# A change to a kernel

A Trainium2 kernel in raw Bass. Each change is traced through the code before it is run; then its result is given, and at the end why.

## The inputs

From the reference program:

~~~python
kernel_name = 'mk_adaln_ffn_d1_seqx_r8_e2fd5d'
~~~

The reference program's inputs, by name, type and shape:

~~~text
x: float32 [8, 128, 512]
itok_B_2_6: int32 [8]
L0_cond_W_gate: float32 [1376, 512]
L0_cond_W_up: float32 [1376, 512]
L0_cond_W_down: float32 [512, 1376]
L0_cond_A_gate: float32 [1, 16, 16, 512]
L0_cond_B_gate: float32 [1, 16, 1376, 16]
L0_cond_A_up: float32 [1, 16, 16, 512]
L0_cond_B_up: float32 [1, 16, 1376, 16]
L0_cond_A_down: float32 [1, 16, 16, 1376]
L0_cond_B_down: float32 [1, 16, 512, 16]
L0_ffn_w_gate: float32 [1376, 512]
L0_ffn_w_up: float32 [1376, 512]
L0_ffn_w_down: float32 [512, 1376]
~~~

## The kernel

This version passes the check below. Parts that the changes do not touch are left out, as marked.

~~~python
import concourse.bass as bass
from concourse import mybir
from contextlib import ExitStack
P = 128
B = 8
TOK = B * P
HALF = 512
H = 512
KH = H // P
F = 1376
KF = 11
FT = F - (KF - 1) * P
R = 16
NLORA = 16
BLK = 32
QMAX = 65535.0
MAGIC = 12582912.0
BG = F // R
BD = H // P
FLAT = F * H // P
QC = 16 * BLK
QT = FLAT - (KF - 1) * QC
STAGES = 5
GATE, GATED, UP, PROD = 1, 2, 3, 4
def cond_ffn_kernel(nc, x, idx, wg, wu, wd, a_g, b_g, a_u, b_u, a_d, b_d, vg, vu, vd, out):
# ... lines 26 to 32 stand in the diff
        for n in shape[1:]:
            size *= n
        size = (size + 31) // 32 * 32
        if at is None:
            at = (top[0] + 31) // 32 * 32
            top[0] = at + size
        return nc.alloc_sbuf_tensor_at(name, shape, dt, offset=at), at, at + size
    def new(name, shape, dt=f32):
        return place(name, shape, dt)[0]
    ident = new("ident", [P, P])
    mask = new("mask", [P, B])
    ids = new("ids", [1, B], i32)
    hi_stat = new("hi_stat", [P, STAGES, 2 * KF + 1])
    lo_stat = new("lo_stat", [P, STAGES, 2 * KF + 1])
    rng = new("rng", [P, STAGES, 2])
# ... lines 48 to 57 stand in the diff
    raw = new("raw", [P, 2, H])
    wT_hi = [new(f"wT_hi{s}", [P, KH + 1, P], f32r) for s in range(2)]
    wT_lo = [new(f"wT_lo{s}", [P, KH + 1, P], f32r) for s in range(2)]
    wrow = new("wrow", [P, F])
# ... lines 62 to 67 stand in the diff
    for s in range(2):
        t, _, e = place(f"wdT_hi{s}", [P, KF + 1, P], f32r, e)
        wdT_hi.append(t)
        t, _, e = place(f"wdT_lo{s}", [P, KF + 1, P], f32r, e)
        wdT_lo.append(t)
    e = max(e, e1)
    adT_hi, _, e = place("adT_hi", [P, KF, P], f32r, e)
    adT_lo, _, e = place("adT_lo", [P, KF, P], f32r, e)
    bdT, _, e = place("bdT", [P, H], f32, e)
    w3_hi, _, e3 = place("w3_hi", [P, KF, H], f32r, m_at)
    w3_lo, _, e3 = place("w3_lo", [P, KF, H], f32r, e3)
# ... lines 79 to 89 stand in the diff
    sig_int, _, _ = place("sig_int", [P, 2, TOK], mybir.dt.uint16, c_at + 2 * TOK * 4)
    x_res, _, e = place("x_res", [P, 2, H], f32, c_at + 2 * TOK * 4)
    y_out, _, _ = place("y_out", [P, 2, H], f32, e)
    a_at = top[0]
    act_hi, _, e = place("act_hi", [P, KF, TOK], f32r, a_at)
    act_lo, _, a_end = place("act_lo", [P, KF, TOK], f32r, e)
    top[0] = a_end
    x_nat, _, e = place("x_nat", [P, B, H], f32, a_at)
    a_nat, _, e = place("a_nat", [P, 2, H], f32, e)
    b_nat, _, e = place("b_nat", [P, 2, B, R * R], f32, e)
    bd_nat, _, e = place("bd_nat", [P, B, BD * R], f32, e)
    b_rows, _, e = place("b_rows", [P, 2, R, B * R], f32, e)
    bd_rows, _, e = place("bd_rows", [P, BD, B * R], f32, e)
    aT_hi, _, e = place("aT_hi", [P, 2, KH, P], f32r, e)
    aT_lo, _, e = place("aT_lo", [P, 2, KH, P], f32r, e)
    G, _, e = place("G", [P, KF, TOK], f32, a_at)
    U, _, _ = place("U", [P, KF, TOK], f32, e)
    o_hi, o_lo, e = [], [], xT_at
    for s in range(2):
        t, _, e = place(f"o_hi{s}", [P, KF, P], f32r, e)
        o_hi.append(t)
        t, _, e = place(f"o_lo{s}", [P, KF, P], f32r, e)
        o_lo.append(t)
    o_y, _, e = place("o_y", [P, KF, P], f32, e)
    td_hi, _, e2 = place("td_hi", [P, TOK], f32r, xT_at)
    td_lo, _, _ = place("td_lo", [P, TOK], f32r, e2)
    assert e <= xT_end and top[0] <= nc.sbuf_usable_end, (e, xT_end, top[0], nc.sbuf_usable_end)
    ctx = ExitStack()
    with ctx:
        def sem(name):
            return ctx.enter_context(nc.semaphore(name))
        bank = [ctx.enter_context(nc.psum_tensor(f"bank{i}", [P, HALF], f32)) for i in range(8)]
# ... lines 122 to 127 left out
        wrow_in = sem("wrow_in")
# ... lines 129 to 133 left out
        t_hi_done, t_lo_done = sem("t_hi_done"), sem("t_lo_done")
        tr_done = sem("tr_done")
        w_hi, w_lo = sem("w_hi"), sem("w_lo")
# ... lines 137 to 147 stand in the diff
        out_free = sem("out_free")
# ... lines 149 to 155 stand in the diff
        gy, gn, gs, gk, gq = sem("gy"), sem("gn"), sem("gs"), sem("gk"), sem("gq")
        q_ranged = sem("q_ranged")
        ry, rn = sem("ry"), sem("rn")
# ... lines 159 to 162 left out
        stored = [sem(f"stored{i}") for i in range(2)]
        block = ctx.enter_context(nc.Block())
        COND_UNITS = 2 * KF
# ... lines 166 to 174 stand in the diff
        def _(sp):
            sp.dma_start(ids[0:1, :], idx.rearrange("(a n) -> a n", a=1)).then_inc(ids_in, 16)
            for h in range(2):
# ... lines 178 to 182 left out
            for b in range(B):
                i = lora(b)
                for m, a in enumerate((a_g, a_u)):
                    sp.dma_start(a_nat[b * R:(b + 1) * R, m, :], a[0, ds(i, 1), :, :].rearrange("a r h -> (a r) h")).then_inc(a_in, 16)
            for s, w in enumerate((wg, wu)):
                sp.dma_start(raw[:, s, :], w[0:P, :]).then_inc(raw_in[s], 16)
            for b in range(B):
                i = lora(b)
                for m, bb in enumerate((b_g, b_u)):
                    sp.dma_start(b_nat[0:BG, m, b, :], bb[0, ds(i, 1), :, :].rearrange("a (p j) r -> p (a j r)", p=BG)).then_inc(b_in[m], 16)
# ... lines 193 to 199 stand in the diff
                sp.dma_start(ad_nat[b * R:(b + 1) * R, :], a_d[0, ds(i, 1), :, :].rearrange("a r h -> (a r) h")).then_inc(ad_in, 16)
            sp.dma_start(wrow[:, :], wd[0:P, :]).then_inc(wrow_in, 16)
            def raw_load(s, rows, n, last):
                sp.wait_ge(tr_done, last)
                sp.dma_start(raw[0:n, s, :], rows).then_inc(raw_in[s], 16)
# ... lines 205 to 229 stand in the diff
            with sp.Fori(0, KH - 1) as t:
# ... lines 231 to 242 stand in the diff
            raw_load(1, s_rows[1][0:P, :], P, F1U + KF - 1)
            raw_load(0, s_rows[1][P:2 * P, :], P, F1U + KF)
            with sp.Fori(0, (KF - 3) // 2) as i:
                for s in range(2):
                    raw_load(1 - s, s_rows[1][ds(i * 2 * P + (2 + s) * P, P), :], P, F2U + 2 * i + s + 1)
# ... lines 248 to 251 left out
            def store(i, s):
                sp.wait_ge(o_sum, 2 * i + s + 3)
                sp.dma_start(out_rows[ds(i * 2 * P + s * P, P), :], y_out[:, s, :]).then_inc(stored[s], 16)
            with sp.Fori(0, B // 2 - 1) as i:
                for s in range(2):
                    store(i, s)
                    sp.dma_start(x_res[:, s, :], x_rows[ds(i * 2 * P + (2 + s) * P, P), :]).then_inc(res_in[s], 16)
# ... lines 259 to 263 left out
        def _(pool):
            nc.gpsimd.memset(hi_stat[:, :, :], 0.0).then_inc(const_ready, 1)
            nc.gpsimd.memset(lo_stat[:, :, :], 0.0).then_inc(const_ready, 1)
            nc.gpsimd.memset(ident[:, :], 0.0).then_inc(const_ready, 1)
# ... lines 268 to 274 left out
            nc.gpsimd.affine_select(out=mask[:, :], in_=mask[:, :], compare_op=ALU.is_ge, fill=0.0, base=R - 1,
                                    pattern=[[R, B]], channel_multiplier=-1).then_inc(const_ready, 1)
            def by_block(t, inv, n):
# ... lines 278 to 285 stand in the diff
            scaled(KF - 1, QT)
# ... lines 287 to 310 stand in the diff
                    n += 1
            return ins
        ALL_K = [(k, P) for k in range(KF - 1)] + [(KF - 1, FT)]
        def half(h):
            return slice(h * HALF, (h + 1) * HALF)
        @block.tensor
        def _(pe):
# ... lines 318 to 332 left out
            def weights_T(s, u, n=P):
                pe.wait_ge(raw_in[s], (u // 2 + 1) * 16 if isinstance(u, int) else u * 8 + (16 - 8 * s))
                for k in range(KH):
                    ins = nc.tensor.transpose(bank[s][:, k * P:k * P + n], raw[0:n, s, k * P:(k + 1) * P], ident[0:n, 0:n])
                ins.then_inc(tr_done, 1)
# ... lines 338 to 351 left out
            for g in range(9):
# ... lines 353 to 356 left out
                for t in range(4):
                    if m < 2:
                        ins = nc.tensor.transpose(bank[6 + g % 2][:, t * BG:(t + 1) * BG],
                                                  b_rows[0:BG, m, 4 * q + t, :], ident[0:BG, 0:BG])
# ... lines 361 to 367 stand in the diff
                    pe.wait_ge((g_free, u_free)[s], 2 * j + h + 1)
                    product(bank[2 + 2 * s + h][0:n, :], [(k, P) for k in range(KH + 1)], n,
# ... lines 370 to 375 stand in the diff
            with pe.Fori(0, KF - 2) as j:
# ... lines 377 to 387 stand in the diff
                    pe.wait_ge(grp_lo, G_ - 1)
                for k, rows in ALL_K[4 * g:4 * g + 4]:
# ... lines 390 to 422 stand in the diff
                    else:
                        pe.wait_ge(out_free, 2 * k0 + h - 1)
# ... lines 425 to 432 stand in the diff
                    if whole_input and h == 1:
                        pe.wait_ge(nq_lo, whole_input)
                    pe.wait_ge(out_free, 2 * u - 35 + h)
# ... lines 436 to 457 stand in the diff
            weights_T(1, F2U)
            inner_unit(F2U - 1, 0, FT)
            weights_T(0, F2U + 1)
            with pe.Fori(0, (KF - 3) // 2) as i:
# ... lines 462 to 468 left out
            pe.wait_ge(grp_hi, 3 * (2 * KH + 1))
            pe.wait_ge(grp_lo, 3 * (2 * KH + 1))
# ... lines 471 to 478 left out
        def rows_of(k0, k1):
            full = min(k1, KF - 1)
            return [(k0, full, P)] + ([(KF - 1, KF, FT)] if k1 == KF else [])
        @block.scalar
        def _(act):
            copy = ACT.Copy
            for g in range(8):
                act.wait_ge(pro_ps, g + 1)
                nc.scalar.activation(xT_hi[:, g % 4, half(g // 4)], bank[g][:, :], copy).then_inc(xt_hi, 1)
            for m in range(2):
                act.wait_ge(pro_ps, 9 + m)
                nc.scalar.activation(aT_hi[:, m, :, :], bank[m][:, :].rearrange("p (k n) -> p k n", k=KH), copy).then_inc(at_hi, 1)
            def t_split(i):
                act.wait_ge((g_free, u_free)[i // 2], i % 2 + 1)
                nc.scalar.activation(t_hi[:, i // 2, half(i % 2)], s_tmp[:, i % 2, :], copy).then_inc(t_hi_done, 1)
            def weights_hi(s, u, n=P, lora=None):
                if lora is not None:
                    nc.scalar.activation(wT_hi[s][:, KH, 0:n], lora, copy)
                act.wait_ge(tr_done, u + 1)
                nc.scalar.activation(wT_hi[s][:, 0:KH, 0:n], bank[s][:, :].rearrange("p (k n) -> p k n", k=KH)[:, :, 0:n],
                                     copy).then_inc(w_hi, 1)
# ... lines 500 to 503 left out
            for g in range(8):
                act.wait_ge(pro_ps, 15 + g)
                nc.scalar.activation(bT[:, g // 4, :].rearrange("p (f j) -> p j f", j=R)[:, 4 * (g % 4):4 * (g % 4) + 4, :],
                                     bank[6 + g % 2][:, 0:4 * BG].rearrange("p (j f) -> p j f", j=4), copy).then_inc(bt_done, 1)
                if g == 3:
                    act.wait_ge(bt_done, 4)
                    weights_hi(0, 0, lora=bT[:, 0, 0:P])
            act.wait_ge(bt_done, 8)
            weights_hi(1, 1, lora=bT[:, 1, 0:P])
# ... lines 513 to 539 stand in the diff
                    return (adT_hi if hi else adT_lo)[:, :, :]
# ... lines 541 to 547 stand in the diff
                dst = group_dst(G_, True)
                if g == 2 and 0 <= t < KH:
                    nc.scalar.activation(dst[:, KF, :], bdT[:, t * P:(t + 1) * P], copy)
                act.wait_ge(grp_ps, G_ + 1)
                src = bank[6 + G_ % 2][:, :].rearrange("p (k n) -> p k n", n=P)
# ... lines 553 to 560 stand in the diff
            for t in range(1, KH):
                for g in range(3):
# ... lines 563 to 581 stand in the diff
                    scaled(cT[:, k, half(h)], cT[:, k, half(h)], 0).then_inc(nq_y, 1)
                if h == 0:
                    act.wait_ge(x_mm, 2 * KH + 2)
                for k in range(KH):
                    act.wait_ge(nq_n, 4 * h + k + 1)
                    nc.scalar.activation(xT_hi[:, k, half(h)], cT[:, k, half(h)], copy).then_inc(nq_hi, 1)
# ... lines 588 to 602 stand in the diff
            act.wait_ge(inv_ready, GATE + 1)
            act.wait_ge(pad_ready, 2)
            def gate_scaled(t):
# ... lines 606 to 608 left out
            for t in range(KF):
                for c in CHAIN[t]:
# ... lines 611 to 617 left out
                    nc.scalar.activation(sig_int[:, c % 2, :], sig[:, c % 2, :], copy, scale=65536.0).then_inc(gk, 1)
# ... lines 619 to 628 left out
            act.wait_ge(mm_done, 2 * (F2U + KF))
            with act.Fori(0, B // 2) as i:
                for s in range(2):
                    act.wait_ge(olo, 2 * i + s + 1)
                    scaled(o_y[:, :, :], G[:, :, ds(i * 2 * P + s * P, P)], PROD).then_inc(oy, 1)
                    act.wait_ge(on, 2 * i + s + 1)
                    act.wait_ge(o_sum, 2 * i + s + 1)
                    nc.scalar.activation(o_hi[s][:, :, :], o_y[:, :, :], copy).then_inc(ohi, 1)
        @block.vector
        def _(dve):
# ... lines 639 to 643 left out
            def low(out, whole, hi):
                return nc.vector.tensor_tensor(out, whole, hi.bitcast(f32), ALU.subtract)
            for g in range(8):
                dve.wait_ge(xt_hi, g + 1)
                low(xT_lo[:, g % 4, half(g // 4)], bank[g][:, :], xT_hi[:, g % 4, half(g // 4)]).then_inc(xt_lo, 1)
            for m in range(2):
                dve.wait_ge(at_hi, m + 1)
                low(aT_lo[:, m, :, :], bank[m][:, :].rearrange("p (k n) -> p k n", k=KH), aT_hi[:, m, :, :]).then_inc(at_lo, 1)
# ... lines 652 to 654 left out
            def t_masked(i):
# ... lines 656 to 660 left out
                masked(s_tmp[:, h, :], bank[2 + i][:, :], h).then_inc((g_free, u_free)[m], 1)
                dve.wait_ge(t_hi_done, i + 1)
                low(t_lo[:, m, half(h)], s_tmp[:, h, :], t_hi[:, m, half(h)]).then_inc((t_lo_done, alo_done)[m], 1)
# ... lines 664 to 676 left out
            def weights_lo(s, u, n=P, lora=None):
                dve.wait_ge(w_hi, u + 1)
                if lora is not None:
                    low(wT_lo[s][:, KH, 0:n], lora, wT_hi[s][:, KH, 0:n])
                low(wT_lo[s][:, 0:KH, 0:n], bank[s][:, :].rearrange("p (k n) -> p k n", k=KH)[:, :, 0:n],
                    wT_hi[s][:, 0:KH, 0:n]).then_inc(w_lo, 1)
            weights_lo(0, 0, lora=bT[:, 0, 0:P])
            weights_lo(1, 1, lora=bT[:, 1, 0:P])
            def scales(parts, stepped, j, done):
                def small(k, ins):
                    ins.then_inc(stepped, 1)
                    dve.wait_ge(stepped, 6 * j + k)
                for t, amax, _, _, _ in parts:
                    ins = nc.vector.tensor_reduce(amax, t.rearrange("p (a b) -> p a b", b=BLK), AX.X, ALU.max,
                                                  apply_absolute_value=True)
                small(1, ins)
                for _, amax, scale, _, _ in parts:
                    ins = nc.vector.tensor_scalar(scale, amax, 1.0 / 7.0, None, ALU.mult)
                small(2, ins)
                for _, amax, scale, _, tmp in parts:
                    ins = nc.vector.scalar_tensor_tensor(tmp, scale, -8.0, amax, ALU.mult, ALU.add)
                small(3, ins)
                for _, _, scale, _, tmp in parts:
                    ins = nc.vector.tensor_tensor(tmp, tmp, scale, ALU.add)
                small(4, ins)
                for _, _, scale, _, tmp in parts:
                    ins = nc.vector.scalar_tensor_tensor(scale, tmp, 1.0 / 7.0, scale, ALU.mult, ALU.add)
                small(5, ins)
                for _, _, scale, _, _ in parts:
                    ins = nc.vector.tensor_scalar(scale, scale, 1e-12, None, ALU.max)
                small(6, ins)
                for _, _, scale, inv, _ in parts:
# ... lines 709 to 752 stand in the diff
                    return (adT_hi if hi else adT_lo)[:, :, :]
                return (wdT_hi if hi else wdT_lo)[t % 2][:, :, :]
            def group_lo(G_):
                g, t = G_ % 3, G_ // 3 - 1
                dve.wait_ge(grp_hi, G_ + 1)
                dst, hi = group_dst(G_, False), group_dst(G_, True)
                if g == 2 and 0 <= t < KH:
                    low(dst[:, KF, :], bdT[:, t * P:(t + 1) * P], hi[:, KF, :])
                src = bank[6 + G_ % 2][:, :].rearrange("p (k n) -> p k n", n=P)
# ... lines 762 to 769 stand in the diff
                dve.wait_ge(td_hi_done, h + 1)
                low(td_lo[:, half(h)], s_tmp[:, h, :], td_hi[:, half(h)]).then_inc(td_lo_done, 1)
# ... lines 772 to 778 stand in the diff
                    for g in range(3):
                        group_lo(3 * t + 6 + g)
# ... lines 781 to 787 stand in the diff
                    evacuate(cT[:, t, half(h)], bank[2 + 2 * ((t + 1) % 2) + h][:, :], 0, slice(c, c + 1))
            def local_range(n):
                step(nc.vector.tensor_reduce(rng[:, n, 0:1], hi_stat[:, n, :], AX.X, ALU.max))
                nc.vector.tensor_reduce(rng[:, n, 1:2], lo_stat[:, n, :], AX.X, ALU.min, negate=True).then_inc(rng_ready, 1)
            def range_scalars(n):
# ... lines 793 to 799 left out
                nc.vector.tensor_tensor(col(INVP), col(INV), a, ALU.mult).then_inc(inv_ready, 1)
# ... lines 801 to 805 left out
            dve.wait_ge(out_free, 2 * KH + 4)
            local_range(0)
            range_scalars(0)
            for h in range(2):
                for k in range(KH):
                    dve.wait_ge(nq_y, 4 * h + k + 1)
                    integers(cT[:, k, half(h)], 0).then_inc(nq_n, 1)
                for k in range(KH):
                    dve.wait_ge(nq_hi, 4 * h + k + 1)
                    low(xT_lo[:, k, half(h)], cT[:, k, half(h)], xT_hi[:, k, half(h)]).then_inc(nq_lo, 1)
            nc.vector.tensor_copy(alpha[:, GATE:GATE + 1], sc[:, 0, S_:S_ + 1])
            nc.vector.tensor_copy(alpha[:, UP:UP + 1], sc[:, 0, S_:S_ + 1])
            def inner_half(dst, i, u, s, t, h, n=P):
# ... lines 819 to 846 stand in the diff
            for h in range(2):
                inner_half(G, GATE, F2U - 2, 1, KF - 2, h)
            weights_lo(1, F2U)
# ... lines 850 to 852 left out
            dve.wait_ge(out_free, 2 * (F2U - 17) + 2)
# ... lines 854 to 859 left out
            def gate_chain(c):
# ... lines 861 to 863 left out
                nc.vector.tensor_tensor_reduce(out=G[:, c, :], in0=G[:, c, :], in1=sig_int[:, c % 2, :], scale=1.0, scalar=0.0,
                                               op0=ALU.mult, op1=ALU.max, accum_out=hi_stat[:, GATED, c:c + 1]).then_inc(gq, 1)
# ... lines 866 to 885 left out
            dve.wait_ge(out_free, 2 * (F2U + KF - 17) + 2)
# ... lines 887 to 896 left out
            for t in range(KF):
# ... lines 898 to 900 left out
                nc.vector.tensor_tensor_reduce(out=G[:, t, :], in0=G[:, t, :], in1=U[:, t, :], scale=1.0, scalar=0.0,
                                               op0=ALU.mult, op1=ALU.max, accum_out=hi_stat[:, PROD, t:t + 1]).then_inc(ep, 1)
# ... lines 903 to 907 left out
            def operand(i, s):
# ... lines 909 to 911 left out
                low(o_lo[s][:, :, :], o_y[:, :, :], o_hi[s][:, :, :]).then_inc(olo, 1)
            def finish(i, s):
# ... lines 914 to 917 left out
                nc.vector.scalar_tensor_tensor(y_out[:, s, :], bank[2 + s][:, :], sc[:, PROD, S_:S_ + 1], x_res[:, s, :],
                                               ALU.mult, ALU.add).then_inc(o_sum, 1)
# ... lines 920 to 952 left out
~~~

## The check

Each version is built for the chip and then run in the instruction-level simulator with its race detector on. The run must end, and the outputs must be finite and agree with the reference within bounds. A version can fail by a data race, a semaphore race, a deadlock, NaN or inf, wrong values, a read of memory that it has not written, or a refusal by the build. The simulator fills memory that was never written with NaN and refuses most reads of bytes that still belong to an earlier tile. The race detector takes semaphore waits and drains, with what follows from them, as order. Queue order serves between TensorE's matmuls and transposes, except in the row-tile case below; on another engine it does not order a compute instruction's write after an earlier compute instruction's read, whatever the distance. It also counts as data races, when nothing orders them, two engines on one PSUM bank and 32-partition quadrant, reads included; two matmuls from different row tiles of one tiling mode into one bank and quadrant; and two Pool instructions in which different Q7 cores both read or both write the same 16 partitions, the cores being counted from each operand's start partition. A wait on an engine's compute instruction covers its earlier compute instructions. Most reads of SBUF or PSUM bytes last written under another tensor's name are refused, padding included.

## Change 1, to the kernel above

~~~diff
--- before.py
+++ after.py
@@ -26,7 +26,7 @@
     f32, f32r, i32 = mybir.dt.float32, mybir.dt.float32r, mybir.dt.int32
     ALU, ACT, AX = mybir.AluOpType, mybir.ActivationFunctionType, mybir.AxisListType
     ds = bass.ds
-    scratch = [nc.dram_tensor(f"quantised_{n}", [F * H], f32, kind="Internal").ap() for n in ("gate", "up")]
+    scratch = [nc.dram_tensor(f"quantised_{n}", [F * H], f32, kind="Internal").ap() for n in ("gate", "up", "down")]
     top = [(nc.sbuf_base + 31) // 32 * 32]
     def place(name, shape, dt, at=None):
         size = 4
@@ -48,10 +48,6 @@
     all_rng = new("all_rng", [P, STAGES, 2])
     sc = new("sc", [P, STAGES, 6])
     alpha = new("alpha", [P, STAGES])
-    d_amax = new("d_amax", [P, F // BLK])
-    d_scale = new("d_scale", [P, F // BLK])
-    d_inv = new("d_inv", [P, F // BLK])
-    d_tmp = new("d_tmp", [P, F // BLK])
     xT_hi = new("xT_hi", [P, KH, TOK], f32r)
     xT_lo, _, xT_end = place("xT_lo", [P, KH, TOK], f32r)
     xT_at = xT_end - 2 * KH * TOK * 4
@@ -62,6 +58,7 @@
     ad_nat = new("ad_nat", [P, F])
     m_at = top[0]
     bT, _, e = place("bT", [P, 2, F], f32, m_at)
+    e = max(e, m_at + 2 * (KF + 1) * P * 4)
     t_hi, _, e = place("t_hi", [P, 2, TOK], f32r, e)
     t_lo, _, e1 = place("t_lo", [P, 2, TOK], f32r, e)
     wdT_hi, wdT_lo, e = [], [], m_at
@@ -79,11 +76,11 @@
     top[0] = max(e, e3)
     c_at = top[0]
     s_tmp, _, e = place("s_tmp", [P, 2, HALF], f32, c_at)
-    q_tile, _, e = place("q_tile", [P, 2, QC], f32, e)
-    q_amax, _, e = place("q_amax", [P, 2, QC // BLK], f32, e)
-    q_tmp, _, e = place("q_tmp", [P, 2, QC // BLK], f32, e)
-    q_scale, _, e = place("q_scale", [P, 2, QC // BLK], f32, e)
-    q_inv, _, e1 = place("q_inv", [P, 2, QC // BLK], f32, e)
+    q_tile, _, e = place("q_tile", [P, 3, QC], f32, e)
+    q_amax, _, e = place("q_amax", [P, 3, QC // BLK], f32, e)
+    q_tmp, _, e = place("q_tmp", [P, 3, QC // BLK], f32, e)
+    q_scale, _, e = place("q_scale", [P, 3, QC // BLK], f32, e)
+    q_inv, _, e1 = place("q_inv", [P, 3, QC // BLK], f32, e)
     cT, _, e = place("cT", [P, KH, TOK], f32, c_at)
     top[0] = max(e, e1)
     sig, _, _ = place("sig", [P, 2, TOK], f32, c_at)
@@ -137,11 +134,10 @@
         mm_done = sem("mm_done")
         g_free, u_free = sem("g_free"), sem("u_free")
         ahi_done, alo_done = sem("ahi_done"), sem("alo_done")
-        q_in = [sem(f"q_in{w}") for w in range(2)]
+        q_in = [sem(f"q_in{w}") for w in range(3)]
         q_inv_done = sem("q_inv_done")
         q_mult, q_round, q_done = sem("q_mult"), sem("q_round"), sem("q_done")
-        q_out = [sem(f"q_out{w}") for w in range(2)]
-        d_inv_done, d_mult, d_round, d_done = sem("d_inv_done"), sem("d_mult"), sem("d_round"), sem("d_done")
+        q_out = [sem(f"q_out{w}") for w in range(3)]
         grp_ps = sem("grp_ps")
         grp_hi, grp_lo = sem("grp_hi"), sem("grp_lo")
         x_mm = sem("x_mm")
@@ -149,7 +145,7 @@
         td_hi_done, td_lo_done = sem("td_hi_done"), sem("td_lo_done")
         rng_ready, all_ready = sem("rng_ready"), sem("all_ready")
         dve_step = sem("dve_step")
-        q_step, d_step = sem("q_step"), sem("d_step")
+        q_step = sem("q_step")
         inv_ready = sem("inv_ready")
         nq_y, nq_n, nq_hi, nq_lo = sem("nq_y"), sem("nq_n"), sem("nq_hi"), sem("nq_lo")
         pad_ready = sem("pad_ready")
@@ -166,9 +162,10 @@
         F1U, F2U = COND_UNITS, COND_UNITS + KF
         CHAIN = [[0], [1], [2, 3], [4], [5, 6], [7], [8, 9], [10], [], [], []]
         ROUND = {8: range(0, 4), 9: range(4, 8), 10: range(8, KF)}
-        flat = [v.rearrange("f h -> (f h)").rearrange("(p n) -> p n", p=P) for v in (vg, vu)]
+        flat = [v.rearrange("f h -> (f h)").rearrange("(p n) -> p n", p=P) for v in (vg, vu, vd)]
         sflat = [s.rearrange("(p n) -> p n", p=P) for s in scratch]
-        s_rows = [scratch[0].rearrange("(f h) -> f h", h=H), scratch[1].rearrange("(f h) -> f h", h=H)]
+        s_rows = [scratch[0].rearrange("(f h) -> f h", h=H), scratch[1].rearrange("(f h) -> f h", h=H),
+                  scratch[2].rearrange("(h f) -> h f", f=F)]
         x_rows = x.rearrange("b t h -> (b t) h")
         out_rows = out.rearrange("b t h -> (b t) h")
         @block.sync
@@ -193,7 +190,7 @@
             for b in range(B):
                 i = lora(b)
                 sp.dma_start(bd_nat[:, b, :], b_d[0, ds(i, 1), :, :].rearrange("a (p j) r -> p (a j r)", p=P)).then_inc(bd_in, 16)
-            for w in range(2):
+            for w in range(3):
                 sp.dma_start(q_tile[:, w, :], flat[w][:, 0:QC]).then_inc(q_in[w], 16)
             for b in range(B):
                 i = lora(b)
@@ -205,25 +202,25 @@
             with sp.Fori(0, KF - 2) as j:
                 for s, w in enumerate((wg, wu)):
                     raw_load(s, w[ds(j * P + P, P), :], P, 2 * j + s + 1)
-                for w in range(2):
-                    sp.wait_ge(q_done, 2 * j + w + 1)
+                for w in range(3):
+                    sp.wait_ge(q_done, 3 * j + w + 1)
                     sp.dma_start(sflat[w][:, ds(j * QC, QC)], q_tile[:, w, :]).then_inc(q_out[w], 16)
-                for w in range(2):
+                for w in range(3):
                     sp.wait_ge(q_out[w], 16 * j + 16)
                     sp.dma_start(q_tile[:, w, :], flat[w][:, ds(j * QC + QC, QC)]).then_inc(q_in[w], 16)
             for s, w in enumerate((wg, wu)):
                 raw_load(s, w[F - FT:F, :], FT, 2 * KF - 4 + s + 1)
             j = KF - 2
-            for w in range(2):
-                sp.wait_ge(q_done, 2 * j + w + 1)
+            for w in range(3):
+                sp.wait_ge(q_done, 3 * j + w + 1)
                 sp.dma_start(sflat[w][:, j * QC:(j + 1) * QC], q_tile[:, w, :]).then_inc(q_out[w], 16)
-            for w in range(2):
+            for w in range(3):
                 sp.wait_ge(q_out[w], 16 * j + 16)
                 sp.dma_start(q_tile[:, w, 0:QT], flat[w][:, FLAT - QT:FLAT]).then_inc(q_in[w], 16)
-            for w in range(2):
-                sp.wait_ge(q_done, 2 * j + w + 3)
+            for w in range(3):
+                sp.wait_ge(q_done, 3 * j + w + 4)
                 sp.dma_start(sflat[w][:, FLAT - QT:FLAT], q_tile[:, w, 0:QT]).then_inc(q_out[w], 16)
-            for w in range(2):
+            for w in range(3):
                 sp.wait_ge(q_out[w], 16 * KF)
             raw_load(0, s_rows[0][0:P, :], P, COND_UNITS - 1)
             raw_load(1, s_rows[0][P:2 * P, :], P, COND_UNITS)
@@ -231,12 +228,12 @@
                 sp.wait_ge(grp_ps, 3 * t + 6)
                 sp.dma_start(wrow[:, :], wd[ds(t * P + P, P), :]).then_inc(wrow_in, 16)
             sp.wait_ge(grp_ps, 3 * KH + 3)
-            sp.dma_start(wrow[:, :], vd[0:P, :]).then_inc(wrow_in, 16)
+            sp.dma_start(wrow[:, :], s_rows[2][0:P, :]).then_inc(wrow_in, 16)
             with sp.Fori(0, KH - 1) as i:
                 for s in range(2):
                     raw_load(s, s_rows[0][ds(i * 2 * P + (2 + s) * P, P), :], P, F1U + 2 * i + s + 1)
                 sp.wait_ge(grp_ps, 3 * i + 3 * KH + 6)
-                sp.dma_start(wrow[:, :], vd[ds(i * P + P, P), :]).then_inc(wrow_in, 16)
+                sp.dma_start(wrow[:, :], s_rows[2][ds(i * P + P, P), :]).then_inc(wrow_in, 16)
             for s in range(2):
                 raw_load(s, s_rows[0][(KF - 3 + s) * P:(KF - 2 + s) * P, :], P, F1U + KF - 5 + s + 1)
             raw_load(0, s_rows[0][F - FT:F, :], FT, F1U + KF - 2)
@@ -278,8 +275,8 @@
                 t = t.rearrange("p (a b) -> p a b", b=BLK)
                 return nc.gpsimd.tensor_tensor(t, t, inv.unsqueeze(2).to_broadcast([P, n // BLK, BLK]), ALU.mult)
             def scaled(j, n):
-                for w in range(2):
-                    pool.wait_ge(q_inv_done, 2 * j + w + 1)
+                for w in range(3):
+                    pool.wait_ge(q_inv_done, 3 * j + w + 1)
                     by_block(q_tile[:, w, 0:n], q_inv[:, w, 0:n // BLK], n).then_inc(q_mult, 1)
             with pool.Fori(0, KF - 1) as j:
                 scaled(j, QC)
@@ -287,24 +284,20 @@
             def share(n):
                 pool.wait_ge(rng_ready, n + 1)
                 nc.gpsimd.partition_all_reduce(all_rng[:, n, :], rng[:, n, :], P, bass.bass_isa.ReduceOp.max).then_inc(all_ready, 1)
-            def down_scaled(i):
-                pool.wait_ge(d_inv_done, i + 1)
-                by_block(wrow[:, :], d_inv[:, :], F).then_inc(d_mult, 1)
-            down_scaled(0)
             share(0)
             pool.wait_ge(x_mm, 2 * (KH + 1))
             pool.wait_ge(all_ready, 1)
             nc.gpsimd.memset(G[FT:P, KF - 1, :], 0.0).then_inc(pad_ready, 1)
             nc.gpsimd.memset(U[FT:P, KF - 1, :], 0.0).then_inc(pad_ready, 1)
             pool.wait_ge(pad_ready, 2)
-            for i in range(1, KH):
-                down_scaled(i)
-            pool.wait_ge(d_mult, KH)
             for n in range(GATE, STAGES):
                 share(n)
-        def product(unit_out, k_tiles, cols, rhs_hi, rhs_lo, lhs_hi, lhs_lo):
+        def product(unit_out, k_tiles, cols, rhs_hi, rhs_lo, lhs_hi, lhs_lo, late=()):
             n, last = 0, 3 * len(k_tiles) - 1
             for k, rows in k_tiles:
+                for at, signal, value in late:
+                    if at == k:
+                        nc.tensor.wait_ge(signal, value)
                 for lhs, rhs in ((lhs_hi, rhs_hi), (lhs_hi, rhs_lo), (lhs_lo, rhs_hi)):
                     ins = nc.tensor.matmul(unit_out, lhs(k)[0:rows, 0:cols], rhs(k)[0:rows, :],
                                            start=(n == 0), stop=(n == last))
@@ -361,7 +354,7 @@
                     else:
                         ins = nc.tensor.transpose(bank[6][:, t * P:(t + 1) * P], bd_rows[:, t, :], ident[:, :])
                 ins.then_inc(pro_ps, 1)
-            def cond_unit(s, j, n=P):
+            def cond_unit(s, j, n=P, between=None):
                 pe.wait_ge(w_hi, 2 * j + s + 1)
                 pe.wait_ge(w_lo, 2 * j + s + 1)
                 for h in range(2):
@@ -370,6 +363,8 @@
                             lambda k: xT_hi[:, k, half(h)] if k < KH else t_hi[:, s, half(h)],
                             lambda k: xT_lo[:, k, half(h)] if k < KH else t_lo[:, s, half(h)],
                             lambda k: wT_hi[s][:, k, :], lambda k: wT_lo[s][:, k, :]).then_inc(mm_done, 1)
+                    if between and h == 0:
+                        between()
             pe.wait_ge(t_hi_done, 4)
             pe.wait_ge(t_lo_done, 2)
             pe.wait_ge(alo_done, 2)
@@ -377,11 +372,6 @@
                 for s in range(2):
                     cond_unit(s, j)
                     weights_T(s, 2 * j + 2 + s)
-            for s in range(2):
-                cond_unit(s, KF - 2)
-                weights_T(s, 2 * KF - 2 + s, FT)
-            for s in range(2):
-                cond_unit(s, KF - 1, FT)
             def group_T(G_, src, g):
                 if G_ >= 2:
                     pe.wait_ge(grp_hi, G_ - 1)
@@ -390,33 +380,39 @@
                     ins = nc.tensor.transpose(bank[6 + G_ % 2][0:rows, (k - 4 * g) * P:(k - 4 * g + 1) * P],
                                               src[:, k * P:k * P + rows], ident[:, :])
                 ins.then_inc(grp_ps, 1)
+            cond_unit(0, KF - 2)
+            weights_T(0, 2 * KF - 2, FT)
             pe.wait_ge(ad_in, 16 * B)
-            for g in range(3):
-                group_T(g, ad_nat, g)
+            group_T(0, ad_nat, 0)
+            group_T(1, ad_nat, 1)
+            cond_unit(1, KF - 2)
+            weights_T(1, 2 * KF - 1, FT)
+            group_T(2, ad_nat, 2)
+            cond_unit(0, KF - 1, FT)
             pe.wait_ge(wrow_in, 16)
-            for g in range(3):
-                group_T(3 + g, wrow, g)
+            group_T(3, wrow, 0)
+            cond_unit(1, KF - 1, FT, between=lambda: group_T(4, wrow, 1))
+            group_T(5, wrow, 2)
             pe.wait_ge(g_free, 2 * KF + 2)
             pe.wait_ge(grp_hi, 3)
             pe.wait_ge(grp_lo, 3)
-            pe.wait_ge(ahi_done, 2 * KF)
-            pe.wait_ge(alo_done, 2 * KF + 2)
+            pe.wait_ge(ahi_done, 2 * KF - 2)
+            pe.wait_ge(alo_done, 2 * KF)
             for h in range(2):
                 product(bank[2 + h][:, :], ALL_K, P, lambda k: act_hi[:, k, half(h)], lambda k: act_lo[:, k, half(h)],
-                        lambda k: adT_hi[:, k, :], lambda k: adT_lo[:, k, :]).then_inc(x_mm, 1)
+                        lambda k: adT_hi[:, k, :], lambda k: adT_lo[:, k, :],
+                        late=((KF - 1, ahi_done, 2 * KF - 1 + h), (KF - 1, alo_done, 2 * KF + 1 + h))).then_inc(x_mm, 1)
             for t in range(KH):
                 if t + 1 < KH:
                     pe.wait_ge(wrow_in, 16 * (t + 2))
-                    for g in range(3):
-                        group_T(3 * t + 6 + g, wrow, g)
+                    group_T(3 * t + 6, wrow, 0)
+                    group_T(3 * t + 7, wrow, 1)
                 else:
                     weights_T(0, F1U)
                     weights_T(1, F1U + 1)
                 pe.wait_ge(grp_hi, 3 * t + 6)
                 pe.wait_ge(grp_lo, 3 * t + 6)
                 for h in range(2):
-                    pe.wait_ge(td_hi_done, h + 1)
-                    pe.wait_ge(td_lo_done, h + 1)
                     k0 = t + 1
                     if k0 == 1:
                         pe.wait_ge(u_free, 2 * KF + h + 1)
@@ -425,8 +421,11 @@
                     product(bank[2 + 2 * (k0 % 2) + h][:, :], ALL_K + [(KF, P)], P,
                             lambda k: act_hi[:, k, half(h)] if k < KF else td_hi[:, half(h)],
                             lambda k: act_lo[:, k, half(h)] if k < KF else td_lo[:, half(h)],
-                            lambda k: wdT_hi[t % 2][:, k, :], lambda k: wdT_lo[t % 2][:, k, :]).then_inc(x_mm, 1)
-            def inner_unit(u, s, n=P, whole_input=None):
+                            lambda k: wdT_hi[t % 2][:, k, :], lambda k: wdT_lo[t % 2][:, k, :],
+                            late=((KF, td_hi_done, h + 1), (KF, td_lo_done, h + 1))).then_inc(x_mm, 1)
+                    if h == 0 and t + 1 < KH:
+                        group_T(3 * t + 8, wrow, 2)
+            def inner_unit(u, s, n=P, whole_input=None, between=None):
                 pe.wait_ge(w_hi, u + 1)
                 pe.wait_ge(w_lo, u + 1)
                 for h in range(2):
@@ -436,22 +435,26 @@
                     product(bank[2 + 2 * (1 - s) + h][0:n, :], [(k, P) for k in range(KH)], n,
                             lambda k: xT_hi[:, k, half(h)], lambda k: xT_lo[:, k, half(h)],
                             lambda k: wT_hi[s][:, k, :], lambda k: wT_lo[s][:, k, :]).then_inc(mm_done, 1)
-            def down_T(i):
-                pe.wait_ge(d_done, i + 1)
-                for g in range(3):
-                    pe.wait_ge(grp_hi, 3 * i + g + 3 * KH + 3 - (g > 0))
-                    pe.wait_ge(grp_lo, 3 * i + g + 3 * KH + 3 - (g > 0))
-                    for k, rows in ALL_K[4 * g:4 * g + 4]:
-                        ins = nc.tensor.transpose(bank[6 + g % 2][0:rows, (k - 4 * g) * P:(k - 4 * g + 1) * P],
-                                                  wrow[:, k * P:k * P + rows], ident[:, :])
-                    ins.then_inc(grp_ps, 1)
+                    if between and h == 0:
+                        between()
+            def down_T(i, g):
+                if g == 0:
+                    pe.wait_ge(wrow_in, 16 * i + 16 * (KH + 1))
+                before = 3 * i + g + 3 * KH + 3 - (0, 2, 1)[g]
+                pe.wait_ge(grp_hi, before)
+                pe.wait_ge(grp_lo, before)
+                for k, rows in ALL_K[4 * g:4 * g + 4]:
+                    ins = nc.tensor.transpose(bank[6 + g % 2][0:rows, (k - 4 * g) * P:(k - 4 * g + 1) * P],
+                                              wrow[:, k * P:k * P + rows], ident[:, :])
+                ins.then_inc(grp_ps, 1)
             pe.wait_ge(nq_lo, 4)
             with pe.Fori(0, (KF - 3) // 2) as i:
                 inner_unit(2 * i + F1U, 0, whole_input=8)
                 weights_T(0, 2 * i + F1U + 2)
-                down_T(i)
-                inner_unit(2 * i + F1U + 1, 1)
+                down_T(i, 0)
+                inner_unit(2 * i + F1U + 1, 1, between=lambda: down_T(i, 1))
                 weights_T(1, 2 * i + F1U + 3)
+                down_T(i, 2)
             inner_unit(F2U - 3, 0)
             weights_T(0, F2U - 1, FT)
             inner_unit(F2U - 2, 1)
@@ -513,27 +516,6 @@
             act.wait_ge(pro_ps, 23)
             nc.scalar.activation(bdT[:, :].rearrange("p (f j) -> p j f", j=BD),
                                  bank[6][:, :].rearrange("p (j f) -> p j f", j=BD), copy).then_inc(bt_done, 1)
-            def cond_tile(j, last, next_tile, n=P, next_n=P, chunk=QC):
-                for h in range(2):
-                    act.wait_ge(mm_done, 4 * j + h + 1)
-                    act.wait_ge(alo_done, 2 * j + h + 1)
-                    nc.scalar.activation(s_tmp[0:n, h, :], bank[2 + h][0:n, :], ACT.Silu).then_inc(g_free, 1)
-                if not last:
-                    act.wait_ge(mm_done, 4 * j + 2)
-                    weights_hi(0, 2 * j + 2, next_n, bT[:, 0, next_tile])
-                for w in range(2):
-                    act.wait_ge(q_mult, 2 * j + w + 1)
-                    nc.scalar.activation(q_tile[:, w, 0:chunk], q_tile[:, w, 0:chunk], ACT.Identity, bias=MAGIC).then_inc(q_round, 1)
-                for h in range(2):
-                    act.wait_ge(u_free, 2 * j + h + 3)
-                    nc.scalar.activation(act_hi[0:n, ds(j, 1), half(h)], s_tmp[0:n, h, :].unsqueeze(1), copy).then_inc(ahi_done, 1)
-                if not last:
-                    act.wait_ge(mm_done, 4 * j + 4)
-                    weights_hi(1, 2 * j + 3, next_n, bT[:, 1, next_tile])
-            with act.Fori(0, KF - 2) as j:
-                cond_tile(j, False, ds(j * P + P, P))
-            cond_tile(KF - 2, False, slice(F - FT, F), next_n=FT)
-            cond_tile(KF - 1, True, None, n=FT, chunk=QT)
             def group_dst(G_, hi):
                 t = G_ // 3 - 1
                 if t < 0:
@@ -541,7 +523,9 @@
                 return (wdT_hi if hi else wdT_lo)[t % 2][:, :, :]
             def group_hi(G_):
                 g, t = G_ % 3, G_ // 3 - 1
-                if g == 0 and 0 <= t < 2:
+                if g == 0 and t == 0:
+                    act.wait_ge(w_lo, COND_UNITS)
+                if g == 0 and t == 1:
                     act.wait_ge(mm_done, 2 * COND_UNITS)
                 if g == 0 and 2 <= t < KH:
                     act.wait_ge(x_mm, 2 * t)
@@ -553,8 +537,33 @@
                 for k0, k1, rows in rows_of(4 * g, min(4 * g + 4, KF)):
                     ins = nc.scalar.activation(dst[0:rows, k0:k1, :], src[0:rows, k0 - 4 * g:k1 - 4 * g, :], copy)
                 ins.then_inc(grp_hi, 1)
-            for g in range(6):
-                group_hi(g)
+            def groups_hi(G_s):
+                for G_ in G_s:
+                    group_hi(G_)
+            def cond_tile(j, last, next_tile, n=P, next_n=P, chunk=QC, groups=((), (), ())):
+                for h in range(2):
+                    act.wait_ge(mm_done, 4 * j + h + 1)
+                    act.wait_ge(alo_done, 2 * j + h + 1)
+                    nc.scalar.activation(s_tmp[0:n, h, :], bank[2 + h][0:n, :], ACT.Silu).then_inc(g_free, 1)
+                if not last:
+                    act.wait_ge(mm_done, 4 * j + 2)
+                    weights_hi(0, 2 * j + 2, next_n, bT[:, 0, next_tile])
+                groups_hi(groups[0])
+                for w in range(3):
+                    act.wait_ge(q_mult, 3 * j + w + 1)
+                    nc.scalar.activation(q_tile[:, w, 0:chunk], q_tile[:, w, 0:chunk], ACT.Identity, bias=MAGIC).then_inc(q_round, 1)
+                groups_hi(groups[1])
+                for h in range(2):
+                    act.wait_ge(u_free, 2 * j + h + 3)
+                    nc.scalar.activation(act_hi[0:n, ds(j, 1), half(h)], s_tmp[0:n, h, :].unsqueeze(1), copy).then_inc(ahi_done, 1)
+                if not last:
+                    act.wait_ge(mm_done, 4 * j + 4)
+                    weights_hi(1, 2 * j + 3, next_n, bT[:, 1, next_tile])
+                groups_hi(groups[2])
+            with act.Fori(0, KF - 2) as j:
+                cond_tile(j, False, ds(j * P + P, P))
+            cond_tile(KF - 2, False, slice(F - FT, F), next_n=FT, groups=((0, 1), (), (2,)))
+            cond_tile(KF - 1, True, None, n=FT, chunk=QT, groups=((3,), (4,), (5,)))
             for h in range(2):
                 act.wait_ge(out_free, h + 3)
                 nc.scalar.activation(td_hi[:, half(h)], s_tmp[:, h, :], copy).then_inc(td_hi_done, 1)
@@ -563,19 +572,14 @@
                     group_hi(3 * t + 3 + g)
             weights_hi(0, F1U)
             weights_hi(1, F1U + 1)
-            def down_round(i):
-                act.wait_ge(d_mult, i + 1)
-                nc.scalar.activation(wrow[:, :], wrow[:, :], ACT.Identity, bias=MAGIC).then_inc(d_round, 1)
-            def down_hi(i):
-                for g in range(3):
-                    act.wait_ge(grp_ps, 3 * i + g + 3 * KH + 4)
-                    src = bank[6 + g % 2][:, :].rearrange("p (k n) -> p k n", n=P)
-                    for k0, k1, rows in rows_of(4 * g, min(4 * g + 4, KF)):
-                        ins = nc.scalar.activation(w3_hi[0:rows, k0:k1, ds(i * P, P)], src[0:rows, k0 - 4 * g:k1 - 4 * g, :], copy)
-                    ins.then_inc(grp_hi, 1)
+            def down_hi(i, g):
+                act.wait_ge(grp_ps, 3 * i + g + 3 * KH + 4)
+                src = bank[6 + g % 2][:, :].rearrange("p (k n) -> p k n", n=P)
+                for k0, k1, rows in rows_of(4 * g, min(4 * g + 4, KF)):
+                    ins = nc.scalar.activation(w3_hi[0:rows, k0:k1, ds(i * P, P)], src[0:rows, k0 - 4 * g:k1 - 4 * g, :], copy)
+                ins.then_inc(grp_hi, 1)
             def scaled(out, in_, n):
                 return nc.scalar.activation(out, in_, ACT.Identity, scale=sc[:, n, INVP:INVP + 1], bias=MAGIC)
-            down_round(0)
             act.wait_ge(inv_ready, 1)
             for h in range(2):
                 for k in range(KH):
@@ -588,15 +592,12 @@
             def next_weights(u, s, n=P):
                 act.wait_ge(mm_done, 2 * u + 2)
                 weights_hi(s, u + 2, n)
-            def gate_turn(i, last):
+            with act.Fori(0, KH) as i:
                 next_weights(2 * i + F1U, 0)
-                down_hi(i)
+                down_hi(i, 0)
+                down_hi(i, 1)
                 next_weights(2 * i + F1U + 1, 1)
-                if not last:
-                    down_round(i + 1)
-            with act.Fori(0, KH - 1) as i:
-                gate_turn(i, False)
-            gate_turn(KH - 1, True)
+                down_hi(i, 2)
             next_weights(F2U - 3, 0, FT)
             next_weights(F2U - 2, 1)
             next_weights(F2U - 1, 0)
@@ -709,44 +710,18 @@
                     nc.vector.reciprocal(inv, scale).then_inc(done, 1)
             def block_scales(j, n):
                 nb = n // BLK
-                for w in range(2):
+                for w in range(3):
                     dve.wait_ge(q_in[w], 16 * j + 16)
                 scales([(q_tile[:, w, 0:n], q_amax[:, w, 0:nb], q_scale[:, w, 0:nb], q_inv[:, w, 0:nb], q_tmp[:, w, 0:nb])
-                        for w in range(2)], q_step, j, q_inv_done)
+                        for w in range(3)], q_step, j, q_inv_done)
             def times_scale(t, scale):
                 t = t.rearrange("p (a b) -> p a b", b=BLK)
                 return nc.vector.scalar_tensor_tensor(t, t, MAGIC, scale.unsqueeze(2).to_broadcast([P, t.shape[1], BLK]),
                                                       ALU.subtract, ALU.mult)
             def block_values(j, n):
-                for w in range(2):
-                    dve.wait_ge(q_round, 2 * j + w + 1)
+                for w in range(3):
+                    dve.wait_ge(q_round, 3 * j + w + 1)
                     times_scale(q_tile[:, w, 0:n], q_scale[:, w, 0:n // BLK]).then_inc(q_done, 1)
-            def down_scales(i):
-                dve.wait_ge(wrow_in, 16 * i + 16 * (KH + 1))
-                scales([(wrow[:, :], d_amax[:, :], d_scale[:, :], d_inv[:, :], d_tmp[:, :])], d_step, i, d_inv_done)
-            def down_values(i):
-                dve.wait_ge(d_round, i + 1)
-                times_scale(wrow[:, :], d_scale[:, :]).then_inc(d_done, 1)
-            def cond_tile(j, last, next_tile, n=P, next_n=P, chunk=QC):
-                block_scales(j, chunk)
-                if not last:
-                    weights_lo(0, 2 * j + 2, next_n, bT[:, 0, next_tile])
-                block_values(j, chunk)
-                for h in range(2):
-                    dve.wait_ge(g_free, 2 * j + h + 3)
-                    dve.wait_ge(mm_done, 4 * j + h + 3)
-                    nc.vector.tensor_tensor(s_tmp[0:n, h, :], bank[4 + h][0:n, :], s_tmp[0:n, h, :], ALU.mult).then_inc(u_free, 1)
-                for h in range(2):
-                    dve.wait_ge(ahi_done, 2 * j + h + 1)
-                    low(act_lo[0:n, ds(j, 1), half(h)], s_tmp[0:n, h, :].unsqueeze(1),
-                        act_hi[0:n, ds(j, 1), half(h)]).then_inc(alo_done, 1)
-                if not last:
-                    weights_lo(1, 2 * j + 3, next_n, bT[:, 1, next_tile])
-            with dve.Fori(0, KF - 2) as j:
-                cond_tile(j, False, ds(j * P + P, P))
-            cond_tile(KF - 2, False, slice(F - FT, F), next_n=FT)
-            cond_tile(KF - 1, True, None, n=FT, chunk=QT)
-            nc.vector.memset(alpha[:, 0:1], 1.0).then_inc(out_free, 2)
             def group_dst(G_, hi):
                 t = G_ // 3 - 1
                 if t < 0:
@@ -762,8 +737,33 @@
                 for k0, k1, rows in rows_of(4 * g, min(4 * g + 4, KF)):
                     ins = low(dst[0:rows, k0:k1, :], src[0:rows, k0 - 4 * g:k1 - 4 * g, :], hi[0:rows, k0:k1, :])
                 ins.then_inc(grp_lo, 1)
-            for g in range(6):
-                group_lo(g)
+            def groups_lo(G_s):
+                for G_ in G_s:
+                    group_lo(G_)
+            def cond_tile(j, last, next_tile, n=P, next_n=P, chunk=QC, groups=((), (), ())):
+                block_scales(j, chunk)
+                if not last:
+                    weights_lo(0, 2 * j + 2, next_n, bT[:, 0, next_tile])
+                groups_lo(groups[0])
+                block_values(j, chunk)
+                for h in range(2):
+                    if h == 1:
+                        groups_lo(groups[1])
+                    dve.wait_ge(g_free, 2 * j + h + 3)
+                    dve.wait_ge(mm_done, 4 * j + h + 3)
+                    nc.vector.tensor_tensor(s_tmp[0:n, h, :], bank[4 + h][0:n, :], s_tmp[0:n, h, :], ALU.mult).then_inc(u_free, 1)
+                for h in range(2):
+                    dve.wait_ge(ahi_done, 2 * j + h + 1)
+                    low(act_lo[0:n, ds(j, 1), half(h)], s_tmp[0:n, h, :].unsqueeze(1),
+                        act_hi[0:n, ds(j, 1), half(h)]).then_inc(alo_done, 1)
+                if not last:
+                    weights_lo(1, 2 * j + 3, next_n, bT[:, 1, next_tile])
+                groups_lo(groups[2])
+            with dve.Fori(0, KF - 2) as j:
+                cond_tile(j, False, ds(j * P + P, P))
+            cond_tile(KF - 2, False, slice(F - FT, F), next_n=FT, groups=((0, 1), (), (2,)))
+            cond_tile(KF - 1, True, None, n=FT, chunk=QT, groups=((3,), (4,), (5,)))
+            nc.vector.memset(alpha[:, 0:1], 1.0).then_inc(out_free, 2)
             for h in range(2):
                 dve.wait_ge(x_mm, h + 1)
                 masked(s_tmp[:, h, :], bank[2 + h][:, :], h).then_inc(out_free, 1)
@@ -772,7 +772,7 @@
             def evacuate(dst, ps, i, col, n=P):
                 nc.vector.tensor_reduce(lo_stat[0:n, i, col], ps, AX.X, ALU.min)
                 nc.vector.tensor_scalar(dst, ps, 1.0, None, ALU.mult, ALU.max, accum_out=hi_stat[0:n, i, col]).then_inc(out_free, 1)
-            for w in range(2):
+            for w in range(3):
                 dve.wait_ge(q_out[w], 16 * KF)
             for t in range(KH):
                 if t + 1 < KH:
@@ -781,7 +781,6 @@
                 else:
                     weights_lo(0, F1U)
                     weights_lo(1, F1U + 1)
-                    down_scales(0)
                 for h in range(2):
                     dve.wait_ge(x_mm, 2 * t + h + 3)
                     c = 2 * t + h
@@ -819,28 +818,23 @@
                 dve.wait_ge(mm_done, 2 * u + h + 1)
                 evacuate(dst[0:n, ds(t, 1), half(h)], bank[2 + 2 * (1 - s) + h][0:n, :].unsqueeze(1), i,
                          ds(2 * t + h, 1), n)
-            def down_lo(i):
-                for g in range(3):
-                    dve.wait_ge(grp_hi, 3 * i + g + 3 * KH + 4)
-                    src = bank[6 + g % 2][:, :].rearrange("p (k n) -> p k n", n=P)
-                    for k0, k1, rows in rows_of(4 * g, min(4 * g + 4, KF)):
-                        ins = low(w3_lo[0:rows, k0:k1, ds(i * P, P)], src[0:rows, k0 - 4 * g:k1 - 4 * g, :],
-                                  w3_hi[0:rows, k0:k1, ds(i * P, P)])
-                    ins.then_inc(grp_lo, 1)
-            def gate_turn(i, last):
+            def down_lo(i, g):
+                dve.wait_ge(grp_hi, 3 * i + g + 3 * KH + 4)
+                src = bank[6 + g % 2][:, :].rearrange("p (k n) -> p k n", n=P)
+                for k0, k1, rows in rows_of(4 * g, min(4 * g + 4, KF)):
+                    ins = low(w3_lo[0:rows, k0:k1, ds(i * P, P)], src[0:rows, k0 - 4 * g:k1 - 4 * g, :],
+                              w3_hi[0:rows, k0:k1, ds(i * P, P)])
+                ins.then_inc(grp_lo, 1)
+            with dve.Fori(0, KH) as i:
                 inner_half(G, GATE, 2 * i + F1U, 0, 2 * i, 0)
-                down_values(i)
                 inner_half(G, GATE, 2 * i + F1U, 0, 2 * i, 1)
                 weights_lo(0, 2 * i + F1U + 2)
-                down_lo(i)
+                down_lo(i, 0)
                 inner_half(G, GATE, 2 * i + F1U + 1, 1, 2 * i + 1, 0)
-                if not last:
-                    down_scales(i + 1)
+                down_lo(i, 1)
                 inner_half(G, GATE, 2 * i + F1U + 1, 1, 2 * i + 1, 1)
                 weights_lo(1, 2 * i + F1U + 3)
-            with dve.Fori(0, KH - 1) as i:
-                gate_turn(i, False)
-            gate_turn(KH - 1, True)
+                down_lo(i, 2)
             for h in range(2):
                 inner_half(G, GATE, F2U - 3, 0, KF - 3, h)
             weights_lo(0, F2U - 1, FT)
~~~

### Trace

1. Diff in order.
 - DRAM `scratch` gains "down".
 - `d_amax`, `d_scale`, `d_inv` and `d_tmp` go.
 - `t_hi` starts at or after `m_at + 2*(KF+1)*P*4`.
 - `q_tile` and its four statistics tensors get three slots; `q_in` and `q_out` get three semaphores; the `d_*` semaphores go.
 - `flat` and `s_rows` gain `vd`.
 - SP moves three chunks per trip, and `wrow` later loads `s_rows[2]`.
 - Pool scales three chunks; `down_scaled` goes.
 - `product` gains `late` waits.
 - PE, ACT and DVE run groups 0 to 5 (banks 6/7, `adT`, `wdT` slot 0) inside cond tiles 9 and 10. Group 3t+8 follows the first x product.
 - `down_T`, `down_hi` and `down_lo` are split by g, and the in-place quantisation of `wrow` disappears.

2. Space. The c region holds `s_tmp` 4096, `q_tile` 3·512·4 = 6144 and four statistics of 192, so 11008 bytes, below `cT` at 16384. In the m region, `t_hi` moves from 11008 to 12288, so `e1` is 28672. `adT_hi` and `adT_lo` (5632 each) and `bdT` (2048) end at 41984, below `w3_lo`'s end at 45056. `top` does not grow there, and the removed tensors shrink it.

3. Is the flat view of `vd` right for blocks of 32? FLAT = 5504 = 4·1376, so each partition holds four whole rows of `vd` [H, F], and 1376 = 43·32. Chunks of 512 and the tail of 384 are whole blocks, so the block boundaries equal the old per-row ones. `"(h f) -> h f"` with f=F restores the rows. The values stay the same.

4. Counts of the three-way pipeline. DVE's `scales` increments `q_inv_done` three times per j. Pool waits 3j+w+1, ACT waits `q_mult` 3j+w+1, DVE waits `q_round` 3j+w+1 and SP waits `q_done` 3j+w+1. For j=0 these are 1,2,3; for j=4, 13,14,15; at the tail `3*j+w+4` with j=9 gives 31,32,33. `stepped` is still six per j. Each `q_out[w]` gets 9+1+1 = 11 stores, matching `16*KF`.

5. Reuse of the third slot. The refill of `q_tile[:,2]` follows `q_out[2]`, which follows `q_done`. DVE rewrites `q_scale` and `q_inv` only after all three `q_in` waits, which descend from the last `times_scale`, itself after `q_round` and `q_mult`. Pool's read of `q_inv` is therefore covered as well.

6. DRAM ordering. Does anything read scratch "down" before it lands? SP waits all three `q_out[w]` at 176 before any `s_rows` load. The full completion count means the data has landed, per the Trainium skill's DMA page. DVE also waits all three before `cT` overwrites the q region.

7. Group 3 writes `wdT_hi[0]` (0 to 6143) and `wdT_lo[0]` (6144 to 12287) over `bT` (0 to 11007) while unit 21 may still run. `bT` readers are the `lora` copies on ACT and DVE. ACT waits `w_lo` at COND_UNITS = 22. The last increment follows `weights_lo(1, 21)`, which waited `w_hi` 22, so the reads of both engines are complete. DVE writes the lo part only after `grp_hi` 4. `t_hi` now starts at 12288, outside slot 0, so unit 21's matmuls still read intact data. Slot 1 overlaps `t_hi`/`t_lo`, but group 6 waits `mm_done` 44.

8. Bank 6 during tile 9: prologue readers? PE has waited `w_hi` 19 and `w_lo` 19 in `cond_unit(0, 9)`. ACT's last prologue read, into `bdT`, precedes `w_hi` 3, and a wait on an engine's compute instruction covers its earlier compute instructions. The same wait orders `bdT`'s write; group 5's reads of it follow ACT's `w_lo` 22 wait.

9. Deadlock in tile 9. PE issues unit 18, transpose 20, groups 0 and 1, unit 19, transpose 21, then group 2 (needs grp 1). ACT does both Silus, weights 20, groups 0 and 1, rounds, `act_hi`, weights 21, group 2. DVE does scales, weights_lo 20, groups 0 and 1, values, multiplies, weights_lo 21, group 2. Each awaited item is issued earlier on its producer without depending on the waiter.

10. Tile 10. PE issues unit 20, group 3 (needs 2), unit 21 first half, group 4 (needs 3), second half, group 5 (needs 4). ACT's group 4 stands after the rounds and before `u_free` 23. DVE's group 4 stands between its two multiplies, and needs only `grp_hi` 5, which does not depend on `u_free` 24. No cycle arises.

11. `late` on the a_d products. Before k=10, tiles 0 to 9 are needed: `ahi_done` 20, and `alo_done` 2+20 = 22 because `t_masked` contributed two. At k=10 the waits are 21+h and 23+h, the exact halves. Banks 2 and 3 are freed by `g_free` 24. The accumulation group stays open during the wait, and nothing else writes its bank.

12. `late` on td. `td_hi` overlays xT, and ACT writes it after `out_free` 3+h, behind `x_mm`, hence behind all cond matmuls. Product t=0 h=0 may begin before td exists, but stops at k=11 until `td_hi_done` and `td_lo_done` reach 1. Those depend on `x_mm` 1, issued before. `cT` over `s_tmp` still follows `x_mm` 3+h, which includes that wait.

13. Group 8 after the first product of t=0. It needs grp 7; ACT's group 6 needs `mm_done` 44 and `grp_ps` 7, both earlier. DVE runs groups 6 to 8 before evacuating bank 4, but for that bank the product needs only `u_free` 23. At t=2 the product needs `out_free` 5, DVE's t=0 evacuation, which precedes groups 9 to 11. At t=3 it needs 7, after group 11, which was issued in t=1. Group 9 (slot 0 again) waits `x_mm` 4 and group 12 waits 6; both precede them on PE. No hang.

14. `down_T` bank reuse. For i=0 the thresholds are 15, 14, 16; for i=2 they are 21, 20, 22; for i=3, 24, 23, 25. For g=1 the last bank 7 user is group 13, count 14, or the previous trip's g=1, count 3i+14. For g=2, bank 6 was this trip's g=0, count 3i+16. Both `grp_hi` and `grp_lo` are waited, so no bank and quadrant is shared.

15. `wrow`. Loads before the loop are 1+3+1 = 5, so `down_T(0,0)` waits 80; three more reach 128 for i=3. The refill waits `grp_ps` 3i+18, which is `down_T(i,2)`. SP has already issued the raw loads for transpose F1U+3 before that wait, so no cycle forms. Removed writers of `wrow` leave only DMA writes and PE reads.

16. Gate loop on DVE: `out_free` order is unchanged, and PE needs 2u-35+h, for u=22: 9 and 10, for u=24: 13 and 14. ACT's `w3_hi` writes follow `next_weights`' `mm_done`, hence every x product; `w3_lo` follows `grp_hi`. The old `adT`, `wdT` and `bdT` readers are finished.

17. Pool's remaining waits, `x_mm` 10 and `all_ready` 1, still guard the G and U padding; the removed `d_mult` wait protected only removed work. All new operands are of kinds legal for their engine: Pool touches SBUF only, and the DMAs are fp32 to fp32 on SP.

18. No fault appears in the printed lines. The riskiest new access is group 3's write of `wdT` slot 0 over `bT` beside live `t_hi`; `act.wait_ge(w_lo, COND_UNITS)` and `e = max(e, m_at + 2 * (KF + 1) * P * 4)` close it. The forecast is a pass, with some doubt left for omitted lines.

Verdict before the run: it passes the check (chance of passing: 88 in 100).

### Result

The version passed the check.

## Why change 1 passed

A near version failed with a data race:

~~~text
PsumBankConflict: PSUM bank conflict (core 0): PE WRITE(bank6) and the earlier Activation READ(bank6) both use PSUM bank 6, partitions 0-31, and nothing orders them: the earlier instruction is Activation instruction #190 and engine PE is only synchronized with Activation instructions through #188.
Prior Instruction I-2599 : ACT Activation out=[dt.float32r@w3_hi_77_set:R[Activation_tmp_2597][[5632, 128], [512, 4], [1, 128]]] in=[dt.float32@bank6_set:[[512, 128], [1, 512]], 0, 1, 0] func=ActivationFunctionType.Copy  update:S[grp_hi]++1
[cut]
~~~

From that version to this one:

~~~diff
--- before.py
+++ after.py
@@ -441,5 +441,5 @@
                 if g == 0:
                     pe.wait_ge(wrow_in, 16 * i + 16 * (KH + 1))
-                before = 3 * i + g + 3 * KH + 3 - g
+                before = 3 * i + g + 3 * KH + 3 - (0, 2, 1)[g]
                 pe.wait_ge(grp_hi, before)
                 pe.wait_ge(grp_lo, before)
~~~

The tightest place is `down_T(i, g)`. It writes `bank[6 + g % 2]`, so g=0 and g=2 share bank 6 within one trip, and g=1 uses bank 7. Before g=2 overwrites bank 6, this trip's g=0 must be evacuated by both ACT and DVE, which is count 3i+16 of `grp_hi` and `grp_lo`.

The passing line `before = 3 * i + g + 3 * KH + 3 - (0, 2, 1)[g]` gives 3i+15, 3i+14 and 3i+16. Each equals the number of evacuations up to the bank's last user.

The near version's `- g` gives 3i+15 for every g. That suffices for g=0 and is one more than g=1 needs, but it is one short for g=2. Its message shows an Activation read of bank 6 into `w3_hi` with four 128-column tiles, which fits `down_hi(i, 0)`. The PE write is not printed in full, but the differing line changes the wait of only one bank 6 write, the g=2 transpose.

The deciding rule is in the check's text and the message: two engines on one PSUM bank and 32-partition quadrant must be ordered. The Trainium skill's PSUM page says such overlap raises `PSUM_COLLISION` on the chip.

The trace in hindsight. Step 14 decided it: thresholds 15, 14, 16 for i=0 and 24, 23, 25 for i=3 recount correctly, and it names "bank 6 was this trip's g=0, count 3i+16", the ordering that the near version lacked. Step 18 ranked the `wdT` slot 0 write over `bT` as riskiest, while the near run failed at the bank reuse that step 14 had already closed. The pass agrees with the no-deadlock findings of steps 9, 10 and 13 under the simulator only. The doubt that step 18 left for omitted lines is settled for the check, not for the chip.

To carry over. When a transpose and evacuation sequence that alternates over two PSUM banks is split into separately placed parts, recompute for each part the evacuation count of that bank's last user, including across the loop's wrap. With three parts on two banks, the bank chosen by `g % 2` anew in each trip, the distance is not uniform.
